# Reordering the hand-over from the last attention batch to the early expert tiles on the tensor, vector and pool engines

A Trainium2 kernel in raw Bass, reviewed for correctness before it was run.

## The reference

~~~python
import numpy as np
import jax
import jax.numpy as jnp
def _softmax(x, axis=-1):
    return jax.nn.softmax(x, axis=axis)
def _gelu(x):
    return jax.nn.gelu(x, approximate=True)
def _silu(x):
    return jax.nn.silu(x)
def _sigmoid(x):
    return jax.nn.sigmoid(x)
def _layernorm(x, axis=-1, eps=1e-05):
    m = jnp.mean(x, axis=axis, keepdims=True)
    v = jnp.var(x, axis=axis, keepdims=True)
    return (x - m) / jnp.sqrt(v + eps)
def _scatter_add(tgt, idx, src, axis=0):
    return tgt.at[idx].add(src)
def _segment_sum(src, seg, n):
    return jax.ops.segment_sum(src, seg, n)
kernel_name = 'mk_adaln_d1_jaxref_r8_cdbb3a'
def setup_inputs(seed: int=0):
    np.random.seed(seed)
    _w = jnp.asarray
    def _L0_attn_setup():
        import jax, jax.numpy as jnp
        import numpy as np
        B, S, HID, QK, H = (2, 256, 256, 256, 16)
        DK, DV = (QK // H, HID // H)
        EPS = 1e-05
        key = jax.random.key(seed)
        ks = jax.random.split(key, 8)
        sd = 1.0 / np.sqrt(HID)
        inp = {'x': jax.random.normal(ks[0], (B, S, HID), jnp.float32), 'wq': jax.random.normal(ks[1], (HID, QK), jnp.float32) * sd, 'bq': jnp.zeros((QK,), jnp.float32), 'wk': jax.random.normal(ks[2], (HID, QK), jnp.float32) * sd, 'bk': jnp.zeros((QK,), jnp.float32), 'wv': jax.random.normal(ks[3], (HID, HID), jnp.float32) * sd, 'bv': jnp.zeros((HID,), jnp.float32), 'wg': jax.random.normal(ks[4], (HID, HID), jnp.float32) * sd, 'bg': jnp.zeros((HID,), jnp.float32), 'wo': jax.random.normal(ks[5], (HID, HID), jnp.float32) * sd, 'bo': jnp.zeros((HID,), jnp.float32), 'gn_w': jnp.ones((HID,), jnp.float32), 'gn_b': jnp.zeros((HID,), jnp.float32), 'gamma': 1.0 - jnp.exp(jnp.linspace(-np.log(32.0), -np.log(512.0), H)).astype(jnp.float32)}
        return inp
    _L0_attn_in = _L0_attn_setup()
    def _L0_ffn_setup():
        import jax, jax.numpy as jnp
        import numpy as np
        NUM_EXPERTS = 8
        TOP_K = 2
        EMB = 256
        MLP = 512
        B, S = (4, 128)
        key = jax.random.key(seed)
        ks = jax.random.split(key, 5)
        scale_x = 1.0
        return {'x': jax.random.normal(ks[0], (B, S, EMB), dtype=jnp.float32), 'gate_kernel': jax.random.normal(ks[1], (EMB, NUM_EXPERTS), dtype=jnp.float32) / np.sqrt(EMB), 'w0_kernel': jax.random.normal(ks[2], (NUM_EXPERTS, EMB, MLP), dtype=jnp.float32) / np.sqrt(EMB), 'w1_kernel': jax.random.normal(ks[3], (NUM_EXPERTS, EMB, MLP), dtype=jnp.float32) / np.sqrt(EMB), 'wo_kernel': jax.random.normal(ks[4], (NUM_EXPERTS, MLP, EMB), dtype=jnp.float32) / np.sqrt(MLP)}
    _L0_ffn_in = _L0_ffn_setup()
    _L0_c = _w((lambda *s: np.random.randn(*s).astype(np.float32) * 0.05)(4, 256))
    _L0_wmod = _w((lambda *s: np.random.randn(*s).astype(np.float32) * 0.05)(256, 6 * 256) * 256 ** (-0.5))
    _d = {'L0_attn_x': _L0_attn_in['x'], 'L0_attn_wq': _L0_attn_in['wq'], 'L0_attn_bq': _L0_attn_in['bq'], 'L0_attn_wk': _L0_attn_in['wk'], 'L0_attn_bk': _L0_attn_in['bk'], 'L0_attn_wv': _L0_attn_in['wv'], 'L0_attn_bv': _L0_attn_in['bv'], 'L0_attn_wg': _L0_attn_in['wg'], 'L0_attn_bg': _L0_attn_in['bg'], 'L0_attn_wo': _L0_attn_in['wo'], 'L0_attn_bo': _L0_attn_in['bo'], 'L0_attn_gn_w': _L0_attn_in['gn_w'], 'L0_attn_gn_b': _L0_attn_in['gn_b'], 'L0_attn_gamma': _L0_attn_in['gamma'], 'L0_ffn_gate_kernel': _L0_ffn_in['gate_kernel'], 'L0_ffn_w0_kernel': _L0_ffn_in['w0_kernel'], 'L0_ffn_w1_kernel': _L0_ffn_in['w1_kernel'], 'L0_ffn_wo_kernel': _L0_ffn_in['wo_kernel'], 'L0_c': _L0_c, 'L0_wmod': _L0_wmod}
    _x0 = _d['L0_attn_x']
    _d['L0_attn_x'] = jax.random.normal(jax.random.fold_in(jax.random.key(seed), 1), (4, 512, 256), dtype=_x0.dtype)
    del _x0
    return _d
def reference(L0_attn_x, L0_attn_wq, L0_attn_bq, L0_attn_wk, L0_attn_bk, L0_attn_wv, L0_attn_bv, L0_attn_wg, L0_attn_bg, L0_attn_wo, L0_attn_bo, L0_attn_gn_w, L0_attn_gn_b, L0_attn_gamma, L0_ffn_gate_kernel, L0_ffn_w0_kernel, L0_ffn_w1_kernel, L0_ffn_wo_kernel, L0_c, L0_wmod):
    def _L0_attn_ref(x, wq, bq, wk, bk, wv, bv, wg, bg, wo, bo, gn_w, gn_b, gamma):
        import jax, jax.numpy as jnp
        import numpy as np
        B, S, HID, QK, H = (2, 256, 256, 256, 16)
        DK, DV = (QK // H, HID // H)
        EPS = 1e-05
        b, s, hid = x.shape
        h = gamma.shape[0]
        dk = wq.shape[1] // h
        dv = hid // h
        q = (x @ wq + bq).reshape(b, s, h, dk).transpose(0, 2, 1, 3)
        k = (x @ wk + bk).reshape(b, s, h, dk).transpose(0, 2, 1, 3)
        v = (x @ wv + bv).reshape(b, s, h, dv).transpose(0, 2, 1, 3)
        idx = jnp.arange(s)
        diff = idx[:, None] - idx[None, :]
        expn = jnp.maximum(diff, 0).astype(x.dtype)
        dmask = jnp.where(diff >= 0, gamma[:, None, None] ** expn, 0.0)
        scores = jnp.einsum('bhnd,bhmd->bhnm', q, k) * dmask
        ret = jnp.einsum('bhnm,bhmv->bhnv', scores, v)
        mean = ret.mean(axis=(2, 3), keepdims=True)
        var = ((ret - mean) ** 2).mean(axis=(2, 3), keepdims=True)
        norm = (ret - mean) * jax.lax.rsqrt(var + EPS)
        norm = norm * gn_w.reshape(h, dv)[None, :, None, :] + gn_b.reshape(h, dv)[None, :, None, :]
        ro = norm.transpose(0, 2, 1, 3).reshape(b, s, hid)
        gate = jax.nn.silu(x @ wg + bg)
        out = gate * ro @ wo + bo
        return out
    def _L0_ffn_ref(x, gate_kernel, w0_kernel, w1_kernel, wo_kernel):
        import jax, jax.numpy as jnp
        import numpy as np
        NUM_EXPERTS = 8
        TOP_K = 2
        EMB = 256
        MLP = 512
        B, S = (4, 128)
        gate_logits = jnp.einsum('bsd,de->bse', x, gate_kernel)
        top_k_weights, top_k_indices = jax.lax.top_k(gate_logits, TOP_K)
        top_k_weights = jax.nn.softmax(top_k_weights.astype(jnp.float32), axis=-1).astype(x.dtype)
        one_hot = jax.nn.one_hot(top_k_indices, NUM_EXPERTS, dtype=x.dtype)
        combine = jnp.einsum('bsk,bske->bse', top_k_weights, one_hot)
        h0 = jnp.einsum('bsd,edm->bsem', x, w0_kernel)
        h1 = jnp.einsum('bsd,edm->bsem', x, w1_kernel)
        inter = jax.nn.silu(h0) * h1
        out = jnp.einsum('bse,bsem,emd->bsd', combine, inter, wo_kernel)
        return out
    x = L0_attn_x
    mod = (_silu(L0_c) @ L0_wmod).reshape(L0_c.shape[0], 6, 1, -1)
    sa, ca, ga, sb, cb, gb = (mod[:, 0], mod[:, 1], mod[:, 2], mod[:, 3], mod[:, 4], mod[:, 5])
    ga = (2 * (ga >= 0) - 1) * jnp.maximum(jnp.abs(ga), 0.25)
    gb = (2 * (gb >= 0) - 1) * jnp.maximum(jnp.abs(gb), 0.25)
    h = _layernorm(x, axis=-1) * (1 + ca) + sa
    x = x + ga * _L0_attn_ref(h, L0_attn_wq, L0_attn_bq, L0_attn_wk, L0_attn_bk, L0_attn_wv, L0_attn_bv, L0_attn_wg, L0_attn_bg, L0_attn_wo, L0_attn_bo, L0_attn_gn_w, L0_attn_gn_b, L0_attn_gamma)
    h = _layernorm(x, axis=-1) * (1 + cb) + sb
    x = x + gb * _L0_ffn_ref(h, L0_ffn_gate_kernel, L0_ffn_w0_kernel, L0_ffn_w1_kernel, L0_ffn_wo_kernel)
    return x
_drawn_inputs = setup_inputs
def setup_inputs(seed=0):
    import zlib
    import numpy as np
    out = dict(_drawn_inputs(seed))
    spreads = {'L0_attn_bq': (0.0, 0.45),
     'L0_attn_bk': (0.0, 0.39),
     'L0_attn_bv': (0.0, 0.381),
     'L0_attn_bg': (0.0, 0.438),
     'L0_attn_bo': (0.0, 0.286),
     'L0_attn_gn_w': (1.0, 0.2),
     'L0_attn_gn_b': (0.0, 0.416)}
    factors = {}
    for name, (base, spread) in spreads.items():
        noise = np.random.default_rng([zlib.crc32(name.encode()), seed]).standard_normal(out[name].shape)
        drawn = base * np.exp(spread * noise) if base else spread * noise
        out[name] = jnp.asarray(drawn.astype(out[name].dtype))
    for name, factor in factors.items():
        out[name] = (out[name] * factor).astype(out[name].dtype)
    return out
~~~

## The kernel before

This version passed the check below.

Parts that the change does not touch are left out, as marked.

~~~python
from contextlib import ExitStack
import concourse.bass as bass
from concourse import mybir
F32 = mybir.dt.float32
F32R = mybir.dt.float32r
I32 = mybir.dt.int32
U32 = mybir.dt.uint32
ALU = mybir.AluOpType
ACT = mybir.ActivationFunctionType
AX = mybir.AxisListType
P = 128
B, S, D = 4, 512, 256
H, DH = 16, 16
FT = D // P
HPT = H // FT
NC = S // P
NTOK = B * S
E, F = 8, 512
KF = F // P
TOPK = 2
EPS = 1e-5
COMB, TOK, GB, ROW = D, D + E, D + E + 1, D + E + 1 + D
META = ROW - D
REGION = NTOK + P
PAD_ROW = E * REGION
N_TILES = (NTOK * TOPK + E * (P - 1)) // P
EARLY = 9
assert EARLY <= -(-((B - 2) * S * TOPK - E * (P - 1)) // P)
WE = FT * F * 2 + KF * D
CH = 64
NCH = S // CH
PAIRS = 4
SETS = 2
# ... lines 34 to 56 left out
LATER = ("h2T0", "h2T1", "logits", "rank")
class Ring:
# ... lines 59 to 66 left out
    def drain_of(self, i):
        w = self.who[i]
        return self.drained[w], self.who[:i + 1].count(w)
    def drains(self, b, name):
        return self.drain_of(self.place[b, name])
    def free(self, b, name, back=None):
        i = self.place[b, name] - (back or len(self.banks))
        return self.drain_of(i) if i >= 0 else None
def adaln_block(nc, x, wq, bq, wk, bk, wv, bv, wg, bg, wo, bo, gn_w, gn_b, gamma,
                gate_k, w0, w1, wo_e, c, wmod, out):
    ctx = ExitStack()
    with ctx:
        offset = {}
        def sb(name, shape, dt=F32):
            offset[name] = nc.sbuf_base
            return ctx.enter_context(nc.sbuf_tensor(name, shape, dt))
        def sem(name):
            return ctx.enter_context(nc.semaphore(name))
        ctx.enter_context(nc.allow_non_contiguous_dma(reason="small vectors"))
        routed = nc.dram_tensor("routed", [PAD_ROW + P, ROW], F32, kind="Internal").ap()
        gb_dram = nc.dram_tensor("gb_dram", [B, D], F32, kind="Internal").ap()
        gsc_dram = nc.dram_tensor("gsc_dram", [B, 3 * D], F32, kind="Internal").ap()
# ... lines 89 to 176 left out
        ps = [ctx.enter_context(nc.psum_tensor(f"ps{i}", [P, 512], F32)) for i in range(8)]
# ... lines 178 to 212 left out
        SMALL, CONSTS = 16 * 9, 12
        SCATTERS = 16 * TOPK * NC
# ... lines 215 to 219 left out
        def run_steps(eng, step, first=0):
            loops = (N_TILES - 1 - EARLY) // 4
            for i in range(first, EARLY):
                step(i, i)
            eng.wait_ge(tab_ready, 4)
            with eng.Fori(0, loops) as j:
                loop_loads[0] = 2 * j
# ... lines 227 to 264 left out
        def _(sp):
# ... lines 266 to 292 left out
            def store_x(b, done_sem):
                wait(sp, tail.drains(b, "wo23"))
                sp.dma_start(out_v[b], xs[:, b * NC:(b + 1) * NC, :]).then_inc(done_sem, 16)
            def fill_gb(b):
# ... lines 297 to 317 left out
            def load_rows(i, s):
                r = sp.value_load(table(i)[0:1, 0, bass.ds(i, 1)], min_val=0, max_val=PAD_ROW)
                sp.wait_ge(row_used, i + 1)
                sp.dma_start(rows[s % 2], routed[bass.ds(r, P), :]).then_inc(row_in[s % 2], 16)
            sp.wait_ge(tab_ready, 2)
            sp.wait_ge(scattered, SCATTERS * (B - 2))
            for i in range(EARLY):
# ... lines 325 to 332 left out
                if i == 7:
# ... lines 334 to 336 left out
                    for e in range(E):
                        r = sp.value_load(padi[0:1, e:e + 1], min_val=0, max_val=PAD_ROW - P)
                        sp.dma_start(routed[bass.ds(r, P), :], tmpl).then_inc(pad_out, 16)
            sp.wait_ge(tab_ready, 4)
            sp.wait_ge(tmpl_out, 16)
            sp.wait_ge(pad_out, 16 * E)
# ... lines 343 to 354 left out
        def _(pool):
# ... lines 356 to 393 left out
            def group_power(b):
                wait(pool, tail.drains(b, "gn"))
                g.tensor_tensor(grs[:, :], gve[:, :], mhalf[:, 0:FT], ALU.pow).then_inc(grstd, 1)
            def decay_q(b, ft):
# ... lines 398 to 413 left out
            def scale_wo(b):
                if b:
                    pool.wait_ge(tail.full, tail.filled(b - 1, "wo23"))
                pool.wait_ge(ga_in[b % 2], 16 * (b // 2 + 1))
                g.tensor_tensor(wob[:, :, :], wo_s[:, :, :], ga_bc[:, b % 2:b % 2 + 1, :].broadcast_to([P, FT, D]),
                                ALU.mult).then_inc(wob_ready, 1)
            def add_bias(b):
# ... lines 421 to 426 left out
                g.tensor_tensor(xb, xb, bog.broadcast_to([P, NC, D]), ALU.add).then_inc(x1_ready, 1)
            def scatter(b, tiles):
                if 0 in tiles:
                    settle(pool, [(idx_ready, b + 1), (row_ready, b + 1), (gb_rows, 16 * NC * (b + 1)),
# ... lines 431 to 438 left out
            for b in range(B):
# ... lines 440 to 444 left out
                if p >= 1:
                    scatter(p - 1, range(NC))
                if p >= 0:
                    second_scale(p)
                if b == 0:
                    for later in range(1, B):
                        first_scale(later)
                    pool.wait_ge(wo_in, 16 * 2)
                scale_wo(b)
                add_bias(b)
                if p >= 0:
                    modulate(p)
            group_power(B - 1)
            scatter(B - 2, range(NC))
            second_scale(B - 1)
            def weights_lo(i, s):
                e = pool.value_load(table(i)[0:1, 1, bass.ds(i, 1)], min_val=0, max_val=E - 1)
                pool.wait_ge(w_hi_ready[1], i + (1 - EARLY))
                g.tensor_tensor(w_lo[1], expert_up(e, 1), w_hi[1].bitcast(F32), ALU.subtract)\
                    .then_inc(w_lo_ready[1], 1)
            def add_rows(i, s, first=False):
                if not first:
                    pool.wait_ge(added, 16 * i)
                    pool.sem_inc(added_ok, 1)
                settle(pool, [(y_done, i + 3)], pool_passed)
                g.indirect_dma_start(out, bass.IndirectOffsetOnAxis(
                    ap=meta[s % 4][:, TOK - D:TOK - D + 1].bitcast(I32), axis=0), ey[s % 2], None,
                    compute_op=ALU.add).then_inc(added, 16)
                if not (isinstance(i, int) and not EARLY <= i + 3 < N_TILES):
                    weights_lo(i + 3, s + 3)
            pool.wait_ge(x2_out, 16 * (B - 1))
            pool.wait_ge(prod_ready, FT * B)
            g.memset(tmpl, 0.0).then_inc(tmpl_zero, 1)
            pool.wait_ge(tmpl_zero, 1)
            g.iota(tmpl[:, TOK:TOK + 1].bitcast(I32), [[0, 1]], base=NTOK, channel_multiplier=1).then_inc(tmpl_ready, 1)
            for i in range(EARLY):
                add_rows(i, i, first=i == 0)
                if i == 2:
                    modulate(B - 1)
                if i in (4, 5):
                    scatter(B - 1, (2 * i - 8, 2 * i - 7))
                if i == EARLY - 4:
                    pool.wait_ge(tab_ready, 4)
            pool.wait_ge(x2_last, 16)
            loops = (N_TILES - 3 - EARLY) // 4
            with pool.Fori(0, loops) as j:
                for s in range(EARLY, EARLY + 4):
                    add_rows(4 * j + s, s)
            for i in range(EARLY + 4 * loops, N_TILES):
                add_rows(i, i)
        @block.scalar
        def _(act):
            a = nc.scalar
            act.wait_ge(c_in, 16)
            a.activation(c_t, c_s, ACT.Tanh, scale=0.5).then_inc(tanh_c, 1)
            act.dma_start(bq_s[:, :], col(bq)).then_inc(bq_in, 16)
            for s, v in ((bk_s, bk), (bg_s, bg), (gnw_s, gn_w), (gnb_s, gn_b)):
                act.dma_start(s[:, :], col(v)).then_inc(small_in, 16)
            act.dma_start(bv_bc[:, :], bv.partition_broadcast(P)).then_inc(small_in, 16)
            act.dma_start(bo_bc[:, :], bo.partition_broadcast(P)).then_inc(small_in, 16)
            act.dma_start(gam_bc[:, :], gamma.partition_broadcast(P)).then_inc(small_in, 16)
            for ft in range(FT):
                act.dma_start(gcol[:, ft:ft + 1], gamma[ft * HPT:(ft + 1) * HPT].unsqueeze(1).unsqueeze(2)
                              .broadcast_to([HPT, DH, 1])).then_inc(small_in, 16)
            def normed(b):
                act.wait_ge(shift1, b + 1)
                if b:
                    act.wait_ge(tail.full, tail.filled(b - 1, "stO"))
                for t in range(NC):
                    i = NC * b + t
                    a.activation(xn[:, t, :], tile_of_x(i), ACT.Identity, scale=rs1[:, i:i + 1],
                                 bias=nmr1[:, i:i + 1]).then_inc(xn_ready, 1)
            def features(b):
                for ft in range(FT):
                    act.wait_ge(front.full, front.filled(b, f"hT{ft}"))
                    a.activation(hT[:, ft, :], front.bank(b, f"hT{ft}")[:, :], ACT.Identity,
                                 scale=ca1T[:, ft, b:b + 1], bias=saT[:, ft, b:b + 1])\
                        .then_inc(front.drained["act"], 1)
            def queries(b):
                for ft in range(FT):
# ... lines 525 to 543 left out
            def group_normed(b):
                act.wait_ge(gn_ab, b + 1)
                for ft in range(FT):
                    for r in range(2):
                        a.activation(ro[:, ft, :].rearrange("p (t r n) -> p t r n", r=2, n=CH)[:, :, r, :],
                                     ret_of(r, ft), ACT.Identity, scale=gA[:, ft:ft + 1],
                                     bias=gB[:, ft:ft + 1]).then_inc(ro_ready, 1)
            def h2_features(b, tiles=range(FT)):
                for ft in tiles:
# ... lines 553 to 605 left out
            def weights_hi(i, s, which):
                if isinstance(i, int) and i == EARLY:
                    act.wait_ge(tab_ready, 4)
                    act.wait_ge(we_in, 16 * 3 * E)
                e = act.value_load(table(i)[0:1, 1, bass.ds(i, 1)], min_val=0, max_val=E - 1)
                if not (isinstance(i, int) and i == EARLY):
                    settle(act, [((up0_full, up1_full)[which], i)], act_passed)
                a.copy(w_hi[which], expert_up(e, which)).then_inc(w_hi_ready[which], 1)
            def act_step(i, s, between=None):
                if not (isinstance(i, int) and not 0 <= i - 1 < N_TILES):
                    turn_back(i - 1, s - 1)
                if between is not None:
                    between()
                if not (isinstance(i, int) and i >= N_TILES):
                    tanh_part(i, s)
# ... lines 621 to 633 left out
        def _(dve):
# ... lines 635 to 747 left out
            def states(b):
                dve.wait_ge(qd_ready, FT * b + FT)
                for r, n in enumerate(("stE", "stO")):
                    dve.wait_ge(tail.full, tail.filled(b, n))
                    for ft in range(FT):
# ... lines 753 to 759 left out
                        else:
                            ins.then_inc(st_masked, 1)
                wait(dve, tail.drains(b, "stO"))
                dve.wait_ge(st_masked, 2 * b + 2)
                flat = [t[:, :, :, :].rearrange("p f d c -> p (f d c)") for t in (state, gch, stm)]
# ... lines 765 to 769 left out
            def masks(b, u):
                if u:
                    dve.wait_ge(z_done, FT * b + (1 if b == B - 1 else FT))
                for j in range(PAIRS):
                    n = f"s{u}{j}"
# ... lines 775 to 794 left out
            def group_variance(b):
                dve.wait_ge(tail.full, tail.filled(b, "gn"))
                v.scalar_tensor_tensor(out=gve[:, :], in0=tail.bank(b, "gn")[:, 8:8 + FT], scalar=EPS,
                                       in1=gav[:, :, 1], op0=ALU.add, op1=ALU.add).then_inc(tail.drained["dve"], 1)
            def group_scale(b):
                dve.wait_ge(grstd, b + 1)
                tl.link(v.scalar_tensor_tensor(out=gA[:, :], in0=grs[:, :], scalar=0.5, in1=gnw_s[:, :],
# ... lines 802 to 804 left out
            def gated(b):
                dve.wait_ge(z_done, FT * b + FT)
                for ft in range(FT):
                    dve.wait_ge(ro_ready, 2 * FT * b + 2 * ft + 2)
                    v.tensor_tensor(ro[:, ft, :], ro[:, ft, :],
                                    z[:, ft, :],
                                    ALU.mult).then_inc(prod_ready, 1)
            def attention_out(b):
                dve.wait_ge(x1_ready, b + 1)
                for n, t0 in (("wo01", 0), ("wo23", 2)):
# ... lines 815 to 817 left out
                    v.tensor_tensor(xv, xv, att, ALU.add).then_inc(tail.drained["dve"], 1)
                    wait(dve, tail.drains(b, n))
                    for t in range(t0, t0 + 2):
                        tl.inc(v.bn_stats(st2[:, t, :], tile_of_x(NC * b + t)))
# ... lines 822 to 826 left out
            def choose_top(b):
                wait(dve, tail.drains(b, "logits"))
                for t in range(NC):
                    tl.inc(v.max(mx[:, t, :], lg[:, t, :]))
# ... lines 831 to 863 left out
            def rows_of_tokens(b):
                wait(dve, tail.drains(b, "rank"))
                dve.wait_ge(row_ready, b + 1)
                tl.link(v.tensor_tensor(pos[:, :, :], pos[:, :, :], ebase[:, :].unsqueeze(1).broadcast_to([P, NC, E]), ALU.add))
# ... lines 868 to 887 left out
            def tiles_before(rnd):
                table_full(rnd, 1, "counts")
                ins = v.tensor_scalar(cnti[:, :], table_ps(rnd, "counts")[0:E, 0:1], float(P - 1) * rnd, None, ALU.add)
                if rnd:
                    tb.link(ins)
                else:
                    ins.then_inc(tail.drained["dve"], 1)
                    wait(dve, tail.drains(B - 1, "counts"))
                tb.link(v.tensor_scalar(cnti[:, :], cnti[:, :], 7, None, ALU.logical_shift_right))
                tb.link(v.tensor_copy(tlf[:, :], cnti[:, :]))
                v.tensor_tensor(tls[:, :], tlf[:, :], done[:, :], ALU.subtract).then_inc(tls_ready, 1)
            def tile_columns(rnd):
# ... lines 900 to 902 left out
                if rnd:
                    tb.link(ins)
                else:
                    ins.then_inc(tail.drained["dve"], 1)
                    wait(dve, tail.drains(B - 1, "firsts"))
                tb.inc(v.tensor_tensor(enc[:, :], stc[:, :], tls[:, :], ALU.add))
                tb.link(v.scalar_tensor_tensor(out=bas[:, :], in0=stc[:, :], scalar=float(-P), in1=base0[:, :],
# ... lines 910 to 922 left out
            def table_rows(rnd):
                table_full(rnd, 3, "fold")
                if rnd:
                    tb.link(v.tensor_copy(tabi[1][:, :, 0:EARLY], tabi[0][:, :, 0:EARLY]))
                lo, hi = (EARLY, N_TILES) if rnd else (0, EARLY)
                src = table_ps(rnd, "fold")
                v.tensor_scalar(tabi[rnd][:, 0, lo:hi], src[0:1, 128 + lo:128 + hi], float(PAD_ROW), None,
                                ALU.add).then_inc(tab_ready, 1)
                ins = v.tensor_copy(tabi[rnd][:, 1, lo:hi], src[0:1, 128 + N_TILES + lo:128 + N_TILES + hi])
                if rnd:
                    ins.then_inc(tab_ready, 1)
                else:
                    ins.then_inc(tail.drained["dve"], 1)
                    wait(dve, tail.drains(B - 1, "fold"))
                    dve.sem_inc(tab_ready, 1)
                dve.wait_ge(tab_ready, 2 * rnd + 2)
            for b in range(B):
                p, last = b - 1, b == B - 1
                if p >= 0:
# ... lines 942 to 948 left out
                    if last:
                        tiles_of_experts(0)
                    group_scale(p)
                    gated(p)
                rows_v(b, "v01", 0)
# ... lines 954 to 969 left out
                if last:
                    table_rows(0)
                else:
                    gates(b, 1)
                if b == 0:
                    first_stats(3)
                masks(b, 1)
                if p >= 0:
# ... lines 978 to 980 left out
                    choose_weights(p)
            def take_rows(i, s):
                dve.wait_ge(rt_full, i + 1)
                turned = ps[4][:, 0:D].rearrange("p (k n) -> p k n", k=FT)
                if early(i):
                    v.tensor_copy(rT[s % 2], turned).then_inc(rt_dve, 1)
                else:
                    v.tensor_copy(rT_hi[s % 2], turned).then_inc(rt_hi, 1)
                    dve.wait_ge(rt_hi, i + (1 - EARLY))
                    v.tensor_tensor(rT_lo[s % 2], turned, rT_hi[s % 2].bitcast(F32), ALU.subtract).then_inc(rt_dve, 1)
                dve.wait_ge(added_ok, i + 1)
                v.tensor_copy(meta[s % 4][:, :].bitcast(I32), rows[s % 2][:, D:ROW].bitcast(I32)).then_inc(row_used, 1)
            def silu_mul(i, s):
                dve.wait_ge(th_done, i + 1)
                v.scalar_tensor_tensor(out=eth[s % 2], in0=eth[s % 2], scalar=1.0, in1=up_ps[s % 2][0][:, :],
                                       op0=ALU.add, op1=ALU.mult).then_inc(in_done, 1)
            def hidden(i, s):
                dve.wait_ge(up1_full, i + 1)
                dve.wait_ge(in_done, 2 * i + 5)
                dve.wait_ge(it_full, i + 1)
                v.tensor_tensor(ein[s % 2], eth[s % 2], up_ps[s % 2][1][:, :], ALU.mult).then_inc(in_done, 1)
            def weighted(i, s):
                e = dve.value_load(table(i)[0:1, 1, bass.ds(i, 1)], min_val=0, max_val=E - 1)
                dve.wait_ge(dn_full, i + 3)
                dve.wait_ge(added_ok, i + 3)
                v.scalar_tensor_tensor(out=ey[s % 2], in0=down_ps,
                                       scalar=meta[s % 4][:, bass.ds(e, 1)], in1=meta[s % 4][:, GB - D:META],
                                       op0=ALU.mult, op1=ALU.mult).then_inc(y_done, 1)
            def weights_lo(i, s):
                e = dve.value_load(table(i)[0:1, 1, bass.ds(i, 1)], min_val=0, max_val=E - 1)
                dve.wait_ge(w_hi_ready[0], i + (1 - EARLY))
                v.tensor_tensor(w_lo[0], expert_up(e, 0), w_hi[0].bitcast(F32), ALU.subtract)\
                    .then_inc(w_lo_ready[0], 1)
            def dve_step(i, s, hidden_made=False):
                const = isinstance(i, int)
                if not hidden_made and not (const and not 0 <= i - 1 < N_TILES):
                    hidden(i - 1, s - 1)
                if not (const and not 0 <= i - 2 < N_TILES):
                    weighted(i - 2, s - 2)
                if not (const and not 0 <= i + 1 < N_TILES):
                    take_rows(i + 1, s + 1)
                if not (const and not 0 <= i < N_TILES):
                    silu_mul(i, s)
                if not (const and not EARLY <= i + 1 < N_TILES):
                    weights_lo(i + 1, s + 1)
            b = B - 1
            dve.sem_inc(row_used, 2)
            dve.sem_inc(in_done, 4)
            dve.sem_inc(y_done, 2)
            take_rows(0, 0)
            group_stats(b)
            group_center(b)
            places(b - 1)
            gates(b, 1)
            group_variance(b)
            rows_of_tokens(b - 1)
            group_scale(b)
            take_rows(1, 1)
            silu_mul(0, 0)
            gated(b)
            hidden(0, 0)
            attention_out(b)
            silu_mul(1, 1)
            take_rows(2, 2)
            hidden(1, 1)
            for i in range(2, 8):
                dve_step(i, i, hidden_made=i == 2)
                if i == 3:
                    take_logits(b)
                    choose_top(b)
                    choose_places(b)
                    choose_weights(b)
                elif i == 4:
                    places(b)
                    rows_of_tokens(b)
                    tiles_of_experts(1)
                elif i == 5:
                    tiles_before(1)
                elif i == 6:
                    tile_columns(1)
                elif i == 7:
                    table_rows(1)
            run_steps(dve, dve_step, first=8)
        @block.tensor
        def _(pe):
            mm, tr = nc.tensor.matmul, nc.tensor.transpose
            pe.wait_ge(silu_ready, 1)
            pe.wait_ge(const_ready, CONSTS)
            for k in range(FT):
                last = tr(ps[4][:, k * B:(k + 1) * B], c_t[:, k * P:(k + 1) * P], ident[0:B, 0:B])
            last.then_inc(setup_pe, 1)
            pe.wait_ge(silu_ready, 2)
            pe.wait_ge(wmod_in, 16)
            def mod_columns(u, at):
                for m in range(FT):
                    for k in range(FT):
                        last = mm(ps[5][:, (u * FT + m) * B:(u * FT + m + 1) * B],
                                  wmod_s[:, k, at * D + m * P:at * D + (m + 1) * P], siluT[:, k, 0:B],
                                  start=k == 0, stop=k == FT - 1)
                return last
            mod_columns(0, 0)
            mod_columns(1, 1).then_inc(setup_pe, 1)
# ... lines 1083 to 1099 left out
            def rows_k(b):
                wait(pe, front.drains(b, "k1"))
                for n, c0 in (("kd01", 0), ("kd23", 2)):
                    wait(pe, front.free(b, n))
# ... lines 1104 to 1115 left out
            def state_parts(b):
                wait(pe, front.drains(b, "kd23"))
                wait(pe, front.drains(b, "v23"))
                for n in ("stE", "stO"):
                    wait(pe, tail_free(b, n))
                for t in range(NC):
                    for ft in range(FT):
                        for r in range(2 if t < NC - 1 else 1):
                            for j in range(PAIRS):
                                at = (ft * NC + t) * 2 * DH
                                last = mm(tail.bank(b, "stO" if r else "stE")[32 * j:32 * j + 32, at:at + 2 * DH],
                                          kd[CH * r:CH * r + CH, t, ft * P + 32 * j:ft * P + 32 * j + 32],
                                          heads(vx[CH * r:CH * r + CH, t, ft * D + 64 * j:ft * D + 64 * j + 64], 1),
# ... lines 1129 to 1146 left out
            def from_states(b):
                pe.wait_ge(qd_ready, FT * b + FT)
                pe.wait_ge(state_ready, b + 1)
                pe.wait_ge(ro_ready, 2 * FT * b)
                for c in range(1, NCH):
                    r, t = c % 2, c // 2
                    for ft in range(FT):
                        for j in range(PAIRS):
                            at = (ft * NC + t) * CH
                            mm(ret[r][32 * j:32 * j + 32, at:at + CH], state[32 * j:32 * j + 32, ft, :, c - 1],
                               qd[32 * j:32 * j + 32, ft, c * CH:(c + 1) * CH], start=c < 3 and ft == 0, stop=False,
                               skip_group_check=True)
            def values(b, u):
                wait(pe, front.drains(b, f"s{u}{PAIRS - 1}"))
                for t in range(2):
                    for i in range(FT):
                        for q in range(2):
                            for r in range(2):
                                ft = (i + r) % FT
                                c, tb = 4 * u + 2 * t + r, 2 * u + t
                                at = (ft * NC + tb) * CH
                                for j in range(PAIRS):
                                    v0 = ft * D + 64 * j + 32 * q
                                    last = mm(ret[r][32 * j:32 * j + 32, at:at + CH],
# ... lines 1171 to 1173 left out
                last.then_inc(pv_done, 1)
            def average(b):
                pe.wait_ge(gn_stat, b + 1)
                wait(pe, tail_free(b, "gn"))
                mm(tail.bank(b, "gn")[:, 0:2 * FT], blkavg[:, :], gmv[:, :, :].rearrange("p k m -> p (k m)"),
                   start=True, stop=True).then_inc(gn_full, 1)
            def average_dev(b):
                pe.wait_ge(gn_dev, b + 1)
                mm(tail.bank(b, "gn")[:, 8:8 + FT], blkavg[:, :], gd2[:, :], start=True, stop=True)\
                    .then_inc(tail.full, 1)
            def out_rows(b):
                pe.wait_ge(wob_ready, b + 1)
                pe.wait_ge(prod_ready, FT * b + FT)
                for n, t0 in (("wo01", 0), ("wo23", 2)):
                    wait(pe, tail_free(b, n))
                    for t in range(2):
# ... lines 1190 to 1201 left out
            def router(b):
                wait(pe, tail_free(b, "logits"))
                wait(pe, tail.drains(b, "h2T1"))
                for t in range(NC):
                    for k in range(FT):
# ... lines 1207 to 1209 left out
            def rank(b):
# ... lines 1211 to 1214 left out
                mm(tail_bank(b, "rank")[:, 64:64 + NC * E], ones[:, :], mv, start=True, stop=True).then_inc(tail.full, 1)
            def counts(rnd):
                if rnd:
                    pe.wait_ge(pad_ready, 1)
                    dst, full = table_ps(1, "counts"), table_pe
                else:
                    pe.wait_ge(pad_early, 1)
                    wait(pe, tail_free(B - 1, "counts"))
                    dst, full = table_ps(0, "counts"), tail.full
                rows_so_far = carry[:, 0, :] if rnd else carry_early[:, :]
                mm(dst[0:E, 0:1], rows_so_far, ident[:, 0:1], start=True, stop=True).then_inc(full, 1)
            def firsts(rnd):
                pe.wait_ge(tls_ready, 2 * rnd + 1)
                if rnd:
                    dst, full = table_ps(1, "firsts"), table_pe
                else:
                    wait(pe, tail_free(B - 1, "firsts"))
                    dst, full = table_ps(0, "firsts"), tail.full
                mm(dst[0:E, 1:2], tri[0:E, 0:E], tls[:, :], start=True, stop=True).then_inc(full, 1)
            def fold(rnd):
                pe.wait_ge(tls_ready, 2 * rnd + 2)
                if rnd:
                    dst, full = table_ps(1, "fold"), table_pe
                else:
                    wait(pe, tail_free(B - 1, "fold"))
                    dst, full = table_ps(0, "fold"), tail.full
                mm(dst[0:1, 128:128 + 2 * N_TILES], ones[0:E, 0:1], tab[:, :, :].rearrange("e a n -> e (a n)"),
                   start=True, stop=True).then_inc(full, 1)
            def turn_rows(i, s):
                pe.wait_ge(row_in[s % 2], 16 * row_loads(i, s))
                if not (isinstance(i, int) and i < 1):
# ... lines 1246 to 1258 left out
            for b in range(B):
                p, final = b - 1, b == B - 1
                wait(pe, front.drains(b, "hT1"))
                project(b, "q", wq_s, 0)
                if b == 0:
                    pe.wait_ge(mod2_ready, 2)
                project(b, "q", wq_s, 1)
                if p >= 1:
                    rank(p - 1)
                if p >= 0:
                    average(p)
                project(b, "k", wk_s, 0)
                if p >= 0:
                    average_dev(p)
                project(b, "k", wk_s, 1)
                rows_v(b, "v01", 0)
                if p >= 0:
                    out_rows(p)
                if final:
                    counts(0)
                rows_k(b)
                rows_v(b, "v23", 2)
                project(b, "g", wg_s, 0)
                if b == 0:
                    pe.wait_ge(setup_done, 1)
                    pe.wait_ge(wo_in, 16 * 2)
                state_parts(b)
                if not final:
                    project(b, "g", wg_s, 1)
                scores(b, 0, range(PAIRS))
                if final:
                    firsts(0)
                from_states(b)
                if final:
                    fold(0)
                if p >= 0:
                    turn_h2(p)
                scores(b, 1, (0, 1))
                scores(b, 1, (2, 3))
                if p >= 0:
                    router(p)
                values(b, 0)
                if not final:
                    turn_x(b + 1)
                else:
                    pe.wait_ge(tab_ready, 2)
                    wait(pe, front.drains(b, f"s1{PAIRS - 1}"))
                    turn_rows(0, 0)
                values(b, 1)
            def weights(e, o, n):
                return we[:, bass.ds(e, 1), o:o + n].rearrange("p a n -> p (a n)")
            def up_early(i, s, e, which, done):
                for k in range(FT):
                    last = mm(up_ps[s % 2][which][:, :], rT[s % 2][:, k, :],
                              weights(e, (which * FT + k) * F, F), start=k == 0, stop=k == FT - 1)
                last.then_inc(done, 1)
            def up(i, s, which, done):
                dst = up_ps[s % 2][which][:, :]
                pe.wait_ge(w_hi_ready[which], i + (1 - EARLY))
                for k in range(FT):
                    mm(dst, rT_hi[s % 2][:, k, :], w_hi[which][:, k * F:(k + 1) * F], start=k == 0, stop=False)
                    mm(dst, rT_lo[s % 2][:, k, :], w_hi[which][:, k * F:(k + 1) * F], start=False, stop=False)
                pe.wait_ge(w_lo_ready[which], i + (1 - EARLY))
                for k in range(FT):
                    last = mm(dst, rT_hi[s % 2][:, k, :], w_lo[which][:, k * F:(k + 1) * F],
                              start=False, stop=k == FT - 1)
                last.then_inc(done, 1)
            def turn_hidden(i, s):
                pe.wait_ge(in_done, 2 * i + 6)
                pe.wait_ge(it_act, i + 1)
                for k in range(KF):
                    last = tr(ps[5][:, k * P:(k + 1) * P], ein[s % 2][:, k * P:(k + 1) * P], ident[:, :])
                last.then_inc(it_full, 1)
            def down(i, s):
                e = pe.value_load(table(i)[0:1, 1, bass.ds(i, 1)], min_val=0, max_val=E - 1)
                pe.wait_ge(it_act, i + 2)
                pe.wait_ge(y_done, i + 2)
                for k in range(KF):
                    last = mm(down_ps, eit[s % 2][:, k, :], weights(e, 2 * FT * F + k * D, D),
                              start=k == 0, stop=k == KF - 1)
                last.then_inc(dn_full, 1)
            def upward(i, s, e, which, full):
                if early(i):
                    up_early(i, s, e, which, full)
                else:
                    up(i, s, which, full)
            def pe_step(i, s, between=None, before_second=None, before_down=None):
                e = None
                const = isinstance(i, int)
                here = not (const and i >= N_TILES)
                before = not (const and not 0 <= i - 1 < N_TILES)
                if here:
                    if early(i):
                        e = pe.value_load(table(i)[0:1, 1, bass.ds(i, 1)], min_val=0, max_val=E - 1)
                    pe.wait_ge(rt_dve, i + 1)
                    pe.wait_ge(in_done, 2 * i + 2)
                    upward(i, s, e, 0, up0_full)
                if between is not None:
                    between()
                if before:
                    turn_hidden(i - 1, s - 1)
                if not (const and i + 1 >= N_TILES):
                    turn_rows(i + 1, s + 1)
                if before_second is not None:
                    before_second()
                if here:
                    upward(i, s, e, 1, up1_full)
                if before_down is not None:
                    before_down()
                if before:
                    down(i - 1, s - 1)
            b = B - 1
            pe.wait_ge(we_in, 16 * 3 * E)
            pe.sem_inc(it_full, 2)
            pe.sem_inc(dn_full, 2)
            project(b, "g", wg_s, 1)
            rank(b - 1)
            average(b)
            pe_step(0, 0, before_second=lambda: average_dev(b))
            out_rows(b)
            def banks_drained():
                wait(pe, front.drains(b, "g1"))
            pe_step(1, 1, between=banks_drained, before_down=lambda: wait(pe, tail.drains(b, "wo23")))
            pe_step(2, 2)
            pe_step(3, 3, between=lambda: turn_h2(b, [0]), before_second=lambda: turn_h2(b, [1]),
                    before_down=lambda: router(b))
            pe_step(4, 4, between=lambda: rank(b))
            pe_step(5, 5, between=lambda: counts(1))
            pe_step(6, 6, between=lambda: firsts(1))
            pe_step(7, 7, between=lambda: fold(1))
            run_steps(pe, pe_step, first=8)
_INS = ["attn_x", "attn_wq", "attn_bq", "attn_wk", "attn_bk", "attn_wv", "attn_bv", "attn_wg", "attn_bg", "attn_wo",
        "attn_bo", "attn_gn_w", "attn_gn_b", "attn_gamma", "ffn_gate_kernel", "ffn_w0_kernel", "ffn_w1_kernel",
        "ffn_wo_kernel", "c", "wmod"]
def kernel(**inputs):
    import numpy as _np
    import concourse.bacc as _bacc
    from concourse import mybir as _mybir
    from concourse.bass_utils import run_bass_kernel_spmd as _run
    nc = _bacc.Bacc("TRN2", target_bir_lowering=False, num_devices=1)
    arrays, args = {}, []
    for name in _INS:
        a = _np.ascontiguousarray(inputs[f"L0_{name}"])
        arrays[f"in_{name}_dram"] = a
        args.append(nc.dram_tensor(f"in_{name}_dram", a.shape, _mybir.dt.from_np(a.dtype), kind="ExternalInput").ap())
    o = nc.dram_tensor("out_0_dram", [NTOK + P, D], F32, kind="ExternalOutput").ap()
    adaln_block(nc, *args, o)
    r = _run(nc, [arrays], core_ids=[0])
    return r.results[0]["out_0_dram"][:NTOK].reshape(B, S, D)
~~~

## The change

The change shortens the stretch where the last batch's attention tail overlaps the first expert tiles. The tensor engine runs both group-norm averages before tile 0's matmuls and issues the output projection inside tile 1's step. The vector engine computes the group-norm scale earlier and does tile 1's SiLU product before the attention residual. The pool engine scatters the last batch's rows two tiles earlier, and the second count matmul moves behind tile 5's up projections.

~~~diff
--- before.py
+++ after.py
@@ -480,10 +480,10 @@
             for i in range(EARLY):
                 add_rows(i, i, first=i == 0)
                 if i == 2:
                     modulate(B - 1)
-                if i in (4, 5):
-                    scatter(B - 1, (2 * i - 8, 2 * i - 7))
+                if i in (2, 3):
+                    scatter(B - 1, (2 * i - 4, 2 * i - 3))
                 if i == EARLY - 4:
                     pool.wait_ge(tab_ready, 4)
             pool.wait_ge(x2_last, 16)
             loops = (N_TILES - 3 - EARLY) // 4
@@ -1026,22 +1026,22 @@
             b = B - 1
             dve.sem_inc(row_used, 2)
             dve.sem_inc(in_done, 4)
             dve.sem_inc(y_done, 2)
-            take_rows(0, 0)
             group_stats(b)
             group_center(b)
+            take_rows(0, 0)
             places(b - 1)
             gates(b, 1)
             group_variance(b)
+            group_scale(b)
             rows_of_tokens(b - 1)
-            group_scale(b)
             take_rows(1, 1)
             silu_mul(0, 0)
             gated(b)
             hidden(0, 0)
+            silu_mul(1, 1)
             attention_out(b)
-            silu_mul(1, 1)
             take_rows(2, 2)
             hidden(1, 1)
             for i in range(2, 8):
                 dve_step(i, i, hidden_made=i == 2)
@@ -1299,12 +1299,8 @@
                     router(p)
                 values(b, 0)
                 if not final:
                     turn_x(b + 1)
-                else:
-                    pe.wait_ge(tab_ready, 2)
-                    wait(pe, front.drains(b, f"s1{PAIRS - 1}"))
-                    turn_rows(0, 0)
                 values(b, 1)
             def weights(e, o, n):
                 return we[:, bass.ds(e, 1), o:o + n].rearrange("p a n -> p (a n)")
             def up_early(i, s, e, which, done):
@@ -1371,20 +1367,25 @@
             pe.wait_ge(we_in, 16 * 3 * E)
             pe.sem_inc(it_full, 2)
             pe.sem_inc(dn_full, 2)
             project(b, "g", wg_s, 1)
+            average(b)
             rank(b - 1)
-            average(b)
-            pe_step(0, 0, before_second=lambda: average_dev(b))
-            out_rows(b)
+            pe.wait_ge(tab_ready, 2)
+            wait(pe, front.drains(b, f"s1{PAIRS - 1}"))
+            turn_rows(0, 0)
+            average_dev(b)
+            pe_step(0, 0)
+            pe.wait_ge(ro_ready, 2 * FT * B)
             def banks_drained():
                 wait(pe, front.drains(b, "g1"))
-            pe_step(1, 1, between=banks_drained, before_down=lambda: wait(pe, tail.drains(b, "wo23")))
+            pe_step(1, 1, between=banks_drained, before_second=lambda: out_rows(b),
+                    before_down=lambda: wait(pe, tail.drains(b, "wo23")))
             pe_step(2, 2)
             pe_step(3, 3, between=lambda: turn_h2(b, [0]), before_second=lambda: turn_h2(b, [1]),
                     before_down=lambda: router(b))
             pe_step(4, 4, between=lambda: rank(b))
-            pe_step(5, 5, between=lambda: counts(1))
+            pe_step(5, 5, before_down=lambda: counts(1))
             pe_step(6, 6, between=lambda: firsts(1))
             pe_step(7, 7, between=lambda: fold(1))
             run_steps(pe, pe_step, first=8)
 _INS = ["attn_x", "attn_wq", "attn_bq", "attn_wk", "attn_bk", "attn_wv", "attn_bv", "attn_wg", "attn_bg", "attn_wo",
~~~

## The check

The check is the build for the chip, then a run in the instruction-level simulator with its race detector on. The run must end, and the outputs must be finite and agree with the reference within bounds. The ways it can end:

A. it passes
B. a data race: two accesses to the same memory (SBUF, PSUM or DRAM) that nothing orders, a PSUM bank conflict among them
C. a semaphore race: a wait that different increments can meet, or an increment or clear that is not ordered with a wait and can change what the wait sees
D. deadlock or hang: instructions wait on each other for ever, whether the build finds the cycle, the simulator stops, or the run times out
E. NaN or inf turns up in an output or on the way
F. wrong values: finite, but they differ from the reference by more than the check allows
G. a read of memory that was never written or still holds another tile's data, or an access out of bounds
H. the build refuses the kernel: no space, an operand or instruction that the hardware rules do not allow, or a check of the builder such as low-precision accumulation
I. the chip stops the program with an error

## The review, before the run

**Tail ring and `tail.full`.** `average(b)` now runs before `rank(b - 1)`.
- `average` increments only `gn_full`. The `tail.full` increments come from `rank` and then `average_dev`, so their order is still rank(2), gn(3), wo01(3), wo23(3).
- The vector drains keep that order: `places(b - 1)`, `group_variance(b)`, `attention_out(b)`.
- The old order would have deadlocked with a one-bank ring, because `group_center` precedes `places`. The places of `rank(b - 1)` and `average(b)` therefore use different banks.

**PSUM banks of the early tiles.**
- Previously `out_rows(b)` waited on `prod_ready` before `pe_step(1, 1)`. That wait also proved that `group_normed` had finished reading the `ret` banks.
- `out_rows` now comes after `upward(1, ..., 0)`. The new `pe.wait_ge(ro_ready, 2 * FT * B)` replaces the guard: 4 increments per batch × 4 batches = 16, exact, and all from the scalar engine.
- The vector engine's statistics reads of `ret` precede `gn_ab`, so they are covered too.
- `banks_drained` still precedes `turn_hidden(0)` and `upward(1, ..., 1)`. The `wo23` drain still precedes `down(0)`.
- `turn_rows(0, 0)` moved behind `project(b, "g", wg_s, 1)`. In the old order, a g1 in `ps[4]` would have overwritten the turned rows, so g1 lies elsewhere.

**Vector/tensor cycle at tiles 0 and 1.**
- `group_center` needs `average`. `take_rows(0)` needs `turn_rows(0)`. `group_variance` needs `average_dev`. All three come in that order on the tensor engine.
- `silu_mul(1)` now precedes `attention_out`. It needs `tanh_part(1)`, hence `turn_back(0)` and `turn_hidden(0)`, all reachable before `out_rows`.
- `turn_hidden(0)` waits for `in_done` 6 = 4 initial + `silu_mul(0)` + `hidden(0)`. Both precede `silu_mul(1)`.
- The increment order of `in_done` is unchanged. `hidden(1)` waits for 7, and `turn_hidden(1)` for 8.

**Pool scatter.** The scatter of tiles 0 and 1 blocks Pool after `add_rows(2)` until `rows_of_tokens(3)`, which follows `dve_step(4)`.
- The waits `i + 1` in `take_rows` (four `meta` slots) and `i + 3` in `weighted` (two `ey` slots) imply an initial `added_ok` of 4.
- After `add_rows(2)` it is 6. `dve_step(4)` needs 6 for `take_rows(5)` and 5 for `weighted(2)`.
- `add_rows(2)` increments before it waits for `y_done` 5, so there is no cycle. An initial value of 3 would hang here.
- `take_rows(6)` needs 7, which `add_rows(3)` gives after the scatter is issued.
- `modulate(B - 1)` still precedes the scatter, and the `0 in tiles` call still settles on `idx_ready`, `row_ready` and `gb_rows`.
- Early tiles are whole tiles of batches 0 and 1, so batch 3 writes disjoint rows of `routed`.

**Second count.** `counts(1)` waits for `pad_ready` from vector iteration 4. `tiles_before(1)` reads it only after `dve_step(5)`. Moving it behind `upward(5, ..., 1)` blocks less. The `table_pe` order stays 1, 2, 3.

**`group_scale` before `rows_of_tokens`.** It needs `grstd`. `group_power(B - 1)` precedes `scatter(B - 2)` on Pool, so Pool does not wait on `rows_of_tokens(2)` first. `gA` was last read before `gated(2)` finished.

**Numerics.** No arithmetic changes.

**Least trust: `before_second=lambda: out_rows(b)` together with the earlier `silu_mul(1, 1)`.** Three facts outside the shown text matter.
- `attention_out` now depends on `turn_rows(2)` and so on row load 2. A `store_x(B - 1, ...)` on the sync engine before that load would hang. A later place is the natural one, since load 4 already waits for `take_rows(2)`.
- Scalar work before `tanh_part(1)` that needs the last batch's second norm would also hang. The h2 transposes come only in step 3, so step 2 is the likelier place.
- `eit[0]` and `eth[1]` can now be written before `out_rows` reads `ro` and `wob`. Sharing SBUF with either would race. The set-up and projection buffers die much earlier and are likelier hosts.

The explicit `ro_ready` wait and the kept `rank`/`average_dev` order suggest these dependences were followed through.

Chances: A 64%, B 12%, C 3%, D 14%, E 1%, F 3%, G 2%, H 1%, I 0%.

Forecast: A

## The result

The version passed the check. It also gave the right result on a Trainium2 chip.

## An earlier try

An earlier version of this change failed with a data race:

~~~text
PsumBankConflict: PSUM bank conflict (core 0): PE WRITE(ps0) and the earlier Activation READ(ps0) both use PSUM bank 0, partitions 0-31, and nothing orders them: the earlier instruction is Activation instruction #121 and engine PE is only synchronized with Activation instructions through #117. Two engines may not access one 2048-byte PSUM bank within the same 32-partition quadrant at the same time, reads included and whether or not their bytes overlap (here partitions 0-127 on Activation and 0-127 on PE): the bank is one single-ported RAM per partition and the hardware does not arbitrate. On trn2 the NEFF runs to completion and NRT reports TRAINIUM_NC_ERROR_TYPE_PSUM_COLLISION (NRT_EXEC_COMPLETED_WITH_ERR, code 1004), a colliding read can return corrupted data and a colliding Activation or DVE write is mostly dropped; measured for every pairing of a PE write, an Activation read or write and a DVE read or write in one block, clean across quadrants and across banks. Order the two with a semaphore wait, or put them on different banks. (neuron-cc's scheduler fences such pairs, in a pass concourse does not run; Tile serializes the accesses to each PSUM bank.)
[cut]
~~~

From that version to this one:

~~~diff
--- before.py
+++ after.py
@@ -1362,24 +1362,26 @@
                 if before_down is not None:
                     before_down()
                 if before:
                     down(i - 1, s - 1)
             b = B - 1
             pe.wait_ge(we_in, 16 * 3 * E)
             pe.sem_inc(it_full, 2)
             pe.sem_inc(dn_full, 2)
             project(b, "g", wg_s, 1)
+            average(b)
             rank(b - 1)
-            average(b)
             pe.wait_ge(tab_ready, 2)
             wait(pe, front.drains(b, f"s1{PAIRS - 1}"))
             turn_rows(0, 0)
-            pe_step(0, 0, before_second=lambda: average_dev(b))
+            average_dev(b)
+            pe_step(0, 0)
+            pe.wait_ge(ro_ready, 2 * FT * B)
             def banks_drained():
                 wait(pe, front.drains(b, "g1"))
             pe_step(1, 1, between=banks_drained, before_second=lambda: out_rows(b),
                     before_down=lambda: wait(pe, tail.drains(b, "wo23")))
             pe_step(2, 2)
             pe_step(3, 3, between=lambda: turn_h2(b, [0]), before_second=lambda: turn_h2(b, [1]),
                     before_down=lambda: router(b))
             pe_step(4, 4, between=lambda: rank(b))
             pe_step(5, 5, before_down=lambda: counts(1))
~~~

## Which parts matter

Each of these was run through the same check:

- the change without its part at lines 484 to 485 (from `if i in (4, 5):`) of the kernel before: passed the check
- the change without its part at lines 1303 to 1306 (from `else:`) of the kernel before: failed with a data race ("PsumBankConflict: PSUM bank conflict (core 0): DVE READ(ps4) and the earlier PE WRITE(ps4) both use PSUM bank 4, partitions 0-31, and nothing orders them: the earlier instruction is PE instruction #1478 and engine DVE is only synchronized with PE instructions through #1474. Two engines may not access one 2048-byte PSUM bank within the same 32-partition quadrant at the same time, reads included and whether or not their bytes overlap (here partitions 0-127 on PE and 0-127 on DVE): the bank is one single-ported RAM per partition and the hardware does not ar")
- the change without its part at lines 1375 to 1386 (from `rank(b - 1)`) of the kernel before: deadlocked ("DeadlockException: Deadlock detected! / simulate(): machine quiescent with 18 timeline(s) still parked — deadlock: /   core 0 I-1375: parked on SemWait { wait: SyncWait { sync_type: semaphore, id: 189, ant_name: Some("up0_full"), wait_mode: sem_ge_imm, wait_value: Some(1), wait_reg: None }, receive_overhead_ns: 4 }")

## Why

The version passed the check and was right on the chip. Four places carry the risk.

**Banks of tile 1 against the last batch's `ret`.** In the version before, `out_rows(b)` came before `pe_step(1, 1)`. Its `pe.wait_ge(prod_ready, FT * b + FT)` waits for 8 products. The last of those follows the vector wait `ro_ready` 2 * FT * b + 2 * ft + 2 = 16. So the tensor engine reached tile 1 only after all four reads of `group_normed` in the last batch.

Moving `out_rows` into `before_second` removes that cover from `upward(1, ..., 0)`. The line `pe.wait_ge(ro_ready, 2 * FT * B)` restores it: 2 * 2 * 4 = 16, met only by the last read. The earlier try had moved `out_rows` but lacked this line, and it failed: PE wrote ps0, Activation instruction #121 had read it, and PE was synchronized only through #117.

The Activation read of ps0 fits `group_normed`, but the bank map is left out. The step from that try also moved `average` and `average_dev`; the `ro_ready` wait is the only wait it adds. Those parts were not run apart.

Tile 0 needs no such wait. The passing version before already ran `pe_step(0, 0)` with `average_dev` inside it, so `group_normed` had not yet read `ret` at its first matmuls. The second up projection of tile 0 came behind `average_dev` with no shown wait on `group_normed`, and that version passed too.

**Exactly one `turn_rows(0, 0)`.** Two runs settle this.
- With the `else` branch kept, the call is made twice, and the check reports PE writing ps4 against a DVE read. This fits an extra `rt_full` increment that lets a `take_rows` start one call early; the increment itself is in left-out lines.
- With the later block undone, no call is left. In tensor code order `pe_step(0, 0)` waits for `rt_dve` 1, and only behind that comes `turn_rows(1, 1)`. On the vector engine `take_rows(0, 0)` waits for `rt_full` 1 before it gives `rt_dve`. Nothing produces the first turn, and a timeline parked on `up0_full` 1 agrees.

**Count order in the tail ring.** `average` gives only `gn_full`, so as far as the counts of `tail.full` go it may pass `rank(b - 1)`. `average_dev` gives `tail.full` and stays behind `rank`. Had it also passed `rank`, the increment for "gn" could have met the wait meant for "rank" (not run).

**New waits between engines.**
- `silu_mul(1, 1)` before `attention_out(b)` needs tile 1's first up projection and `turn_hidden(0)`. Both precede the tensor wait for "wo23". A "wo23" wait ahead of `upward(1, ..., 0)` would have closed a cycle (not run).
- `group_scale(b)` now precedes `rows_of_tokens(b - 1)`. On Pool, `group_power(B - 1)` precedes `scatter(B - 2, range(NC))`, so `grstd` does not wait for those rows.
- The scatter after `add_rows(2)` has no trip to spare. If `added_ok` starts at 4, it is 6 there, and `take_rows(5)` in `dve_step(4)` needs 6. One trip earlier it would be 5, and Pool and the vector engine would wait for each other (not run).

The run without the scatter part also passed, so that part is not needed for correctness. No run isolates the vector reordering, the `counts(1)` move, or the order of `average` and `rank`.

## On a chip

This version was run on a Trainium2 chip and gave the right result. That result does not cover every possible timing: the Trainium skill's PSUM page says the hardware does not arbitrate a bank collision, and that near the edge of the overlap a read can be wrong without an error. The safety therefore rests on the waits in the code, such as the one on `ro_ready`.

## The review in hindsight

The review was right, and the step that decided it was the first two points under PSUM banks. It saw that `out_rows` before `pe_step(1, 1)` had served as a guard for `ret`, and it counted the new `ro_ready` wait as 4 × 4 = 16. The earlier try, which had moved `out_rows` without that wait, failed on a PE write against an Activation read of ps0.

The `added_ok` count was also sound. It derived an initial value of 4 from the four `meta` slots and two `ey` slots, and the passing run is consistent with that.

One gap is real. The review placed the new wait before tile 1 but did not say why `pe_step(0, 0)`, which writes `up_ps[0]` ahead of that wait, may overlap `group_normed`. The version before answers it: there the first up projection of tile 0 preceded `average_dev`, so writing a `ret` bank would have destroyed data not yet read. The second up projection had no shown wait on `group_normed` there either, and that version passed.

The review's worry about `store_x`, scalar order and shared SBUF rested on left-out lines. The pass closes it for this version.

## What to carry to other kernels

When a call moves later on an engine, list every access that its waits were covering by accident, then check that a wait of the same reach stands in the old place. Here a wait for products had also kept tile 1's matmuls off a bank still being read. When a call moves between two blocks, confirm that it runs exactly once: two copies gave a race and none gave a deadlock. For counting semaphores shared by several steps, keep the increments in the order in which the waits are numbered.
